# A change to a kernel

A Trainium2 kernel in Tile. Each change is traced through the code before it is run; then its result is given, and at the end why.

## The inputs

From the reference program:

~~~python
kernel_name = 'mk_gps_d2_gnn_r8_799b79'
~~~

The reference program's inputs, by name, type and shape:

~~~text
x: float32 [1250, 1024]
src: int32 [21250]
dst: int32 [21250]
L0_gnn_W: float32 [1024, 1024]
L0_gnn_b: float32 [1024]
L0_mix_Wq: float32 [1024, 1024]
L0_mix_bq: float32 [1024]
L0_mix_Wk: float32 [1024, 1024]
L0_mix_bk: float32 [1024]
L0_mix_Wv: float32 [1024, 1024]
L0_mix_bv: float32 [1024]
L0_mix_Wo: float32 [1024, 1024]
L0_mix_bo: float32 [1024]
L0_mix_projection: float32 [16, 256, 64]
L0_ffn_router_gate: float32 [1024, 8]
L0_ffn_gate_w: float32 [8, 1024, 512]
L0_ffn_up_w: float32 [8, 1024, 512]
L0_ffn_down_w: float32 [8, 512, 1024]
L1_gnn_W_self0: float32 [1024, 1024]
L1_gnn_W_neigh0: float32 [1024, 1024]
L1_gnn_b0: float32 [1024]
L1_gnn_W_self1: float32 [1024, 1024]
L1_gnn_W_neigh1: float32 [1024, 1024]
L1_gnn_b1: float32 [1024]
L1_mix_Wq: float32 [1024, 1024]
L1_mix_bq: float32 [1024]
L1_mix_Wk: float32 [1024, 1024]
L1_mix_bk: float32 [1024]
L1_mix_Wv: float32 [1024, 1024]
L1_mix_bv: float32 [1024]
L1_mix_Wo: float32 [1024, 1024]
L1_mix_bo: float32 [1024]
L1_mix_P: float32 [16, 64, 64]
L1_ffn_w12: float32 [8, 512, 1024]
L1_ffn_w3: float32 [8, 1024, 256]
L1_ffn_gate_w: float32 [8, 1024]
~~~

## The kernel

This version passes the check below. Parts that the changes do not touch are left out, as marked.

~~~python
from contextlib import ExitStack
from itertools import islice
from types import SimpleNamespace
import concourse.bass as bass
import concourse.tile as tile
from concourse import mybir
from concourse.masks import make_identity
from concourse._compat import with_exitstack
F32 = mybir.dt.float32
F32R = mybir.dt.float32r
F16 = mybir.dt.float16
BF16 = mybir.dt.bfloat16
I32 = mybir.dt.int32
U32 = mybir.dt.uint32
AF = mybir.ActivationFunctionType
OP = mybir.AluOpType
AX = mybir.AxisListType
PSUM = bass.MemoryType.PSUM
DRAM = bass.MemoryType.DRAM
P = 128
N = 1250
D = 1024
KB = D // P
T = 10
TS = [min(P, N - P * t) for t in range(T)]
TOK = [slice(P * t, P * t + TS[t]) for t in range(T)]
CHUNKS = [(0, 418), (418, 416), (834, 416)]
GROUPS = [(0, 4), (4, 8), (8, 10)]
NE = 21250
EC = NE // P
EB = 8
ADJ_D = P * 12210
HEADS = 16
F0 = 256
E = 8
I0 = 512
H1 = 256
CAP = 391
SLOTS = 392
WIDTHS = [224, 248, 272, 296, 320, 344, 368, 392]
B = 32
NI = 13
NG = 4
ROWS = NI * B
WAVES = [(0, 4), (4, 8), (8, 10)]
BLOCKS = 10
UC = 4
NU = 12
COLS = NU * UC
COUNTS = [P * (c + 1) for c in range(UC)]
WIDTHS1 = [64, 128, 192, 256, 320, 384, 448, 512]
LN_EPS = 1e-5
EXACT = 4096.0
@with_exitstack
def tile_gps(ctx: ExitStack, tc: tile.TileContext, a: dict, out: bass.AP):
    nc = tc.nc
    const = ctx.enter_context(tc.tile_pool(name="const", bufs=1))
    e = SimpleNamespace(
        wpool=ctx.enter_context(tc.tile_pool(name="weights", bufs=3)),
        small=ctx.enter_context(tc.tile_pool(name="small", bufs=3)),
        psum=ctx.enter_context(tc.tile_pool(name="psum", bufs=8, space=PSUM)))
    dram = ctx.enter_context(tc.tile_pool(name="dram", bufs=1, space=DRAM))
    ctx.enter_context(nc.allow_low_precision(reason="0/1 matrices are exact in bf16, edge counts in float32r"))
    e.ident = const.tile([P, P], F32, name="ident")
    make_identity(nc, e.ident)
    e.eps_t = const.tile([P, 1], F32, name="eps_t")
    nc.vector.memset(e.eps_t, LN_EPS)
    e.iota8 = const.tile([P, T, E], F32, name="iota8")
    nc.gpsimd.iota(e.iota8, pattern=[[0, T], [1, E]], base=0, channel_multiplier=0,
                   allow_small_or_imprecise_dtypes=True)
    e.ones_r = const.tile([P, P], F32R, name="ones_r")
    nc.vector.tensor_scalar(e.ones_r, e.ident, 0.0, 1.0, op0=OP.mult, op1=OP.add)
    e.ones = e.ones_r.bitcast(F32)
    e.dinv = const.tile([P, T], F32, name="dinv")
    e.minv = const.tile([P, T], F32, name="minv")
    e.many = const.tile([1, 1], I32, name="many")
    e.x1n_d = dram.tile([N + 1, D], F32, name="x1n_d")
    e.y_d = dram.tile([E * ROWS + 1, D], F32, name="y_d")
    e.slot_of = const.tile([P, T, 2], I32, name="slot_of")
    e.wts = const.tile([P, T, 2], F32, name="wts")
    e.adj_d = [dram.tile([ADJ_D, 1], F32, name=f"adj{i}_d") for i in range(2)]
    e.key_d = dram.tile([EC + 1, P], F32, name="key_d")
    e.x3n_d = dram.tile([N, D], F32, name="x3n_d")
    e.res_d = [dram.tile([N, D], F32, name=f"res{i}_d") for i in range(4)]
# ... lines 85 to 88 left out
def network(tc: tile.TileContext, a: dict, out: bass.AP, env: SimpleNamespace, exact: bool):
# ... lines 90 to 94 left out
    AGG = F32 if exact else F32R
    turn = [0]
    def evac(dst, src):
        turn[0] += 1
        if turn[0] % 2:
            nc.scalar.copy(dst, src)
        else:
            nc.vector.tensor_copy(dst, src)
    def bank(name):
        return psum.tile([P, 512], F32, name=name, tag="bank")
    def load_w(src, c0, name, rows=D, queue=None):
        w = wpool.tile([P, rows // P, 512], F32, name=name, tag="w")
        (queue or nc.sync).dma_start(w, src[:, c0:c0 + 512].rearrange("(k p) f -> p k f", p=P))
        return w
    def bcast(pool, src, c0, n, name, **kw):
        b = pool.tile([P, n], F32, name=name, **kw)
        nc.sync.dma_start(b, bass.AP(tensor=src.tensor, offset=src.offset + c0, ap=[[0, P], [1, n]]))
        return b
    def layernorm(dst, x, ts, last_on_act=False):
        st = small.tile([P, 2, 6], F32, name="st")
        for j in range(2):
            nc.vector.bn_stats(st[:ts, j, :], x[:, j * 512:(j + 1) * 512])
        mv = small.tile([P, 2], F32, name="mv")
        nc.vector.bn_aggr(mv[:ts], st[:ts].rearrange("p a b -> p (a b)"))
        sd = small.tile([P, 1], F32, name="sd")
        nc.scalar.activation(sd[:ts], mv[:ts, 1:2], AF.Sqrt, bias=eps_t[:ts])
        rs = small.tile([P, 1], F32, name="rs")
        nc.vector.reciprocal(rs[:ts], sd[:ts])
        if last_on_act:
            mm = small.tile([P, 1], F32, name="mm")
# ... lines 125 to 128 left out
    def transpose_rows(dst, src, t, nblk):
        ts = TS[t]
        for b0 in range(0, nblk, 4):
            pt = bank("pt")
            for b in range(4):
                nc.tensor.transpose(pt[:, b * P:b * P + ts], src[:, (b0 + b) * P:(b0 + b + 1) * P], ident[:ts, :ts])
            evac(dst[:, b0:b0 + 4, TOK[t]], pt.rearrange("p (b q) -> p b q", b=4)[:, :, :ts])
    def rows_of(xT, t, w, name, nk=KB, cols=512):
        pr = bank(name)
        for k in range(nk):
            nc.tensor.matmul(pr[:TS[t], :cols], xT[:, k, TOK[t]], w[:, k, :], start=(k == 0), stop=(k == nk - 1))
        return pr
    def parts_of(pool, shape, name):
        return [pool.tile(shape, AGG, name=name + half) for half in (("",) if exact else ("_hi", "_lo"))]
    def split(parts, src, scale=None):
        if scale is None:
            nc.scalar.copy(parts[0], src)
        else:
            nc.scalar.activation(parts[0], src, AF.Copy, scale=scale)
        if not exact:
            if scale is None:
                nc.vector.tensor_sub(parts[1], src, parts[0].bitcast(F32))
            else:
                nc.vector.scalar_tensor_tensor(parts[1], src, scale, parts[0].bitcast(F32), op0=OP.mult,
                                               op1=OP.subtract)
    def residual(pool, i, t, cols, bias):
        xr = pool.tile([P, 512], F32, name="xr", bufs=3)
        nc.sync.dma_start(xr[:TS[t]], (a["x"] if i is None else env.res_d[i])[TOK[t], cols])
        nc.gpsimd.tensor_add(xr[:TS[t]], xr[:TS[t]], bias[:TS[t]])
        return xr
    def by_width(n, widths, work):
        if len(widths) == 1:
            return work(widths[0])
        m = len(widths) // 2
        with tc.If(n <= widths[m - 1]) as cmp:
            by_width(n, widths[:m], work)
        with cmp.Else():
            by_width(n, widths[m:], work)
    s_x0 = ExitStack()
    xT = s_x0.enter_context(tc.tile_pool(name="x0T", bufs=1)).tile([P, KB, N], F32, name="x0T")
    w0 = load_w(a["L0_mix_Wk"], 0, "wk", queue=nc.scalar), load_w(a["L0_mix_Wv"], 0, "wv", queue=nc.scalar)
    def first_rows(lnp, t):
        ts = TS[t]
        xt = lnp.tile([P, D], F32, name="xt")
        nc.sync.dma_start(xt[:ts], a["x"][TOK[t], :])
        xn = lnp.tile([P, D], F32, name="xn")
        layernorm(xn[:ts], xt[:ts], ts)
        transpose_rows(xT, xn[:ts], t, KB)
    def edge_keys(edp, ew, enp):
        ezero = enp.tile([P, 407], F32, name="ezero")
# ... lines 179 to 183 left out
        for j, name in enumerate(("src", "dst")):
            ei = enp.tile([P, EC + 1], I32, name=name + "_i")
# ... lines 186 to 191 left out
            ef = enp.tile([P, EC + 1], F32, name=name + "_f")
            nc.vector.tensor_copy(ef, ei)
            ends.append(ef)
        key = edp.tile([P, EC + 1], F32, name="key")
        nc.vector.scalar_tensor_tensor(key, ends[0], float(N), ends[1], op0=OP.mult, op1=OP.add)
        for c0 in range(0, EC + 1, P):
# ... lines 198 to 200 left out
            kt = ew.tile([P, P], F32, name="keyT")
# ... lines 202 to 204 left out
    def edge_blocks(edp, ew, key):
        spare = edp.tile([P, 1], F32, name="spare")
        nc.gpsimd.iota(spare, pattern=[[0, 1]], base=N * N, channel_multiplier=1, allow_small_or_imprecise_dtypes=True)
        weight = edp.tile([P, P], F32, name="weight")
# ... lines 209 to 211 left out
        cnt = edp.tile([P, EC + 1], F32, name="cnt")
        dup = edp.tile([P, EC + 1], F32, name="dup")
        cell = edp.tile([P, EC + 1], I32, name="cell")
        for b0 in range(0, EC + 1, EB):
            n = min(EB, EC + 1 - b0)
            bs = slice(b0, b0 + n)
            row = ew.tile([P, EB, P], F32, name="keyrow")
            nc.sync.dma_start(row[:, :n, :].rearrange("p c q -> p (c q)"),
                              bass.AP(tensor=key_d.tensor, offset=key_d.offset + b0 * P, ap=[[0, P], [1, n * P]]))
            for c in range(n):
                e = b0 + c
                eq = ew.tile([P, P], BF16, name="eq")
# ... lines 224 to 226 left out
            off = ew.tile([P, EB], F32, name="off")[:, :n]
# ... lines 228 to 236 left out
    def normalized_heads(pool, w, b, dstT, before=lambda t: None):
        ready = None
        for t in range(T):
# ... lines 240 to 244 left out
            q = pool.tile([P, 512], F32, name="q")
            ready = q
            nc.vector.tensor_add(q[:ts], pr[:ts], b[:ts])
            sq = pool.tile([P, 512], F32, name="sq")
            nc.scalar.activation(sq[:ts], q[:ts], AF.Square)
            nr = small.tile([P, 8], F32, name="nr")
# ... lines 251 to 253 left out
            rn = small.tile([P, 8], F32, name="rn")
            nc.vector.reciprocal(rn[:ts], nr[:ts])
            nc.vector.tensor_mul(q[:ts].rearrange("p (h d) -> p h d", h=8), q[:ts].rearrange("p (h d) -> p h d", h=8),
                                 rn[:ts].unsqueeze(2).to_broadcast([ts, 8, 64]))
        return lambda: transpose_rows(dstT, ready[:TS[T - 1]], T - 1, 4)
    s_at0 = ExitStack()
    with tc.tile_pool(name="edges", bufs=1, side="right") as edp, \
            tc.tile_pool(name="mix0", bufs=1, side="right") as mp, \
            tc.tile_pool(name="mix0w", bufs=2, side="right") as mw:
        projT = mp.tile([P, HEADS // 2, F0], F32, name="projT")
        nc.scalar.dma_start(projT, a["L0_mix_projection"])
        kv = mp.tile([P, HEADS, 2, 65], F32, name="kv")
        with tc.tile_pool(name="mix0k", bufs=1, side="right") as kp, ExitStack() as s_edges:
            blocks = iter(())
            for half in range(2):
# ... lines 269 to 272 left out
                knT = kp.tile([P, 4, N], F32, name="knT")
                v = kp.tile([P, T, 8, 65], F32, name="v")
                nc.gpsimd.memset(v[:, :, :, 64:65], 1.0)
                if half == 0:
                    with tc.tile_pool(name="ln0", bufs=2) as lnp:
                        last = normalized_heads(mw, wk, bk, knT, before=lambda t: first_rows(lnp, t))
                else:
                    last = normalized_heads(mw, wk, bk, knT, before=lambda t: next(blocks, None))
                for t in range(T):
                    next(blocks, None)
# ... lines 283 to 288 left out
                def key_features(pair, j):
# ... lines 290 to 296 left out
                    for hh in range(2):
                        kf = kfs[2 * pair + hh, j] = kp.tile([P, 2, F0], F32, name=f"kf{hh}", bufs=6 + 2 * hh)
# ... lines 299 to 303 left out
                nj = T // 2
                coming = iter([(pair, j) for pair in range(4) for j in range(nj)])
                for h in range(8):
                    next(blocks, None)
                    for j in range(nj):
                        for step in islice(coming, nj if h + j == 0 else (h * nj + j + 1) % 2):
                            key_features(*step)
                        if j == 0:
# ... lines 312 to 320 left out
                if half == 0 and not exact:
                    ew = s_edges.enter_context(tc.tile_pool(name="edgew", bufs=2))
                    with tc.tile_pool(name="ends", bufs=1) as enp:
                        blocks = edge_blocks(edp, ew, edge_keys(edp, ew, enp))
        attnT = s_at0.enter_context(tc.tile_pool(name="attn0T", bufs=1)).tile([P, KB, N], F32, name="attn0T")
        with tc.tile_pool(name="mix0q", bufs=1, side="right") as qp:
            for half in range(2):
                wq = load_w(a["L0_mix_Wq"], half * 512, "wq")
                bq = bcast(mw, a["L0_mix_bq"], half * 512, 512, "bqk")
                qnT = qp.tile([P, 4, N], F32, name="qnT")
# ... lines 331 to 333 left out
                def features(u):
# ... lines 335 to 337 left out
                    qf = feats[u] = qp.tile([P, 2, 2, 512], F32, name="qf", bufs=2)
# ... lines 339 to 346 left out
                def attend(u):
# ... lines 348 to 351 left out
                    if g == 0:
                        ats[pair] = qp.tile([P, T, P], F32, name="at", bufs=2)
                    at = ats[pair]
                    for hh in range(2):
# ... lines 356 to 361 left out
                        for i0, i1 in ([(0, 4)] if n == 512 else [(0, 1), (1, 2)]):
                            ts = TS[t0 + i0]
                            den = small.tile([P, 4], F32, name="den")
# ... lines 365 to 368 left out
                def turned(pair):
                    at = ats.pop(pair)
                    for t0, t1 in GROUPS:
                        pt = bank("pat")
                        for i, t in enumerate(range(t0, t1)):
                            nc.tensor.transpose(pt[:, i * P:i * P + TS[t]], at[:TS[t], t, :], ident[:TS[t], :TS[t]])
                        n = sum(TS[t0:t1])
                        nc.scalar.copy(attnT[:, half * 4 + pair, t0 * P:t0 * P + n], pt[:, :n])
                last = normalized_heads(mw, wq, bq, qnT, before=lambda t: features(0) if t == T - 1 else None)
                for u in range(len(units)):
                    if u == 1:
# ... lines 380 to 387 left out
    adj = s_adj.enter_context(tc.tile_pool(name="adj", bufs=1, side="right")).tile([P, T, N], AGG, name="adj")
    with tc.tile_pool(name="wo0", bufs=1) as bp:
        tables = [d[0:N * N, :].rearrange("(s d) o -> s (d o)", d=N) for d in adj_d]
        most = bp.tile([P, T], F32, name="most")
        nc.vector.memset(most, 0.0)
        for s in range(T):
            for c0 in (0, N // 2):
                cols = slice(c0, c0 + N // 2)
                two = []
                for i in range(2):
                    two.append(bp.tile([P, N // 2], F32, name=f"table{i}", bufs=2))
# ... lines 399 to 410 left out
        if not exact:
            most1 = bp.tile([P, 1], F32, name="most1")
# ... lines 413 to 418 left out
    if not exact:
        with tc.tile_pool(name="deg", bufs=1) as dp:
            degs = dp.tile([2, N], F32, name="degs")
# ... lines 422 to 439 left out
    def loops(op):
        for s in range(T):
            own = adj[:TS[s], s, TOK[s]]
            nc.gpsimd.tensor_tensor(own, own.bitcast(F32), ident[:TS[s], :TS[s]], op=op)
    def aggregate(pa, by_node, parts, to, t0=None):
        for s in range(T):
            for i, part in enumerate(parts):
                edges = adj[:TS[s], s, to]
                feats = part[:TS[s], s, :] if by_node else part[:TS[s], s, t0]
                nc.tensor.matmul(pa, edges if by_node else feats, feats if by_node else edges,
                                 start=(s == 0 and i == 0), stop=(s == T - 1 and i == len(parts) - 1))
    def top2(pool, vals, nt):
        mx = pool.tile([P, nt, E], F32, name="mx")
        ix = pool.tile([P, nt, E], U32, name="ix")
# ... lines 454 to 456 left out
        ixf = pool.tile([P, nt, 2], F32, name="ixf")
        nc.vector.tensor_copy(ixf, ix[:, :, 0:2])
        oh = pool.tile([P, 2, nt, E], F32, name="oh")
# ... lines 460 to 463 left out
    def weigh(pool, oh, w, nt, name):
        g = pool.tile([P, nt, E], F32, name=name)
        g2 = pool.tile([P, nt, E], F32, name=name + "2")
        nc.vector.tensor_mul(g, oh[:, 0], w[:, :, 0:1].to_broadcast([P, nt, E]))
        nc.vector.tensor_mul(g2, oh[:, 1], w[:, :, 1:2].to_broadcast([P, nt, E]))
        nc.vector.tensor_add(g, g, g2)
        return g
    loops(OP.add)
    s_gcn, s_route, s_table = ExitStack(), ExitStack(), ExitStack()
    gp = s_gcn.enter_context(tc.tile_pool(name="gcn", bufs=1, side="right"))
    gw = s_gcn.enter_context(tc.tile_pool(name="gcnw", bufs=2, side="right"))
    def gcn_features(half):
        w = load_w(a["L0_gnn_W"], half * 512, "wgcn")
        b = bcast(gp, a["L0_gnn_b"], half * 512, 512, "bgcn")
        hn = parts_of(gp, [P, T, 512], "hn")
        for t in range(T):
            pr = rows_of(xT, t, w, "ph")
            split([h[:TS[t], t, :] for h in hn], pr[:TS[t]], dinv[:TS[t], t:t + 1])
        return hn, b
    def gcn_rows(t, hn, b, x, spread=False):
        pg = bank("pg")
        aggregate(pg[:TS[t]], True, hn, TOK[t])
        r = gw.tile([P, 512], F32, name="rgcn")
        nc.vector.scalar_tensor_tensor(r[:TS[t]], pg[:TS[t]], dinv[:TS[t], t:t + 1], b[:TS[t]],
                                       op0=OP.mult, op1=OP.add)
        if spread:
            nc.scalar.activation(r[:TS[t]], r[:TS[t]], AF.Relu)
            nc.gpsimd.tensor_add(x, r[:TS[t]], x)
        else:
            nc.vector.scalar_tensor_tensor(x, r[:TS[t]], 0.0, x, op0=OP.max, op1=OP.add)
    hn, b = gcn_features(0)
    for t in range(T):
        xr = gw.tile([P, 512], F32, name="xrg", bufs=3)
# ... lines 497 to 501 left out
    rp = s_route.enter_context(tc.tile_pool(name="route0", bufs=1))
    idx = rp.tile([P, E * NG], I32, name="idx")
    idx_q = rp.tile([P, 4, E * NG], I32, name="idx_q")
    taken = rp.tile([1, E], I32, name="taken")
    with tc.tile_pool(name="route0a", bufs=1) as ra, tc.tile_pool(name="route0w", bufs=2) as rw:
        zero = ra.tile([P, KB], F32, name="zero")
# ... lines 508 to 510 left out
        token = ra.tile([P, T, 2], F32, name="token")
        nc.gpsimd.iota(token, pattern=[[P, T], [0, 2]], base=1, channel_multiplier=1,
                       allow_small_or_imprecise_dtypes=True)
        slots = ra.tile([P, P], F32, name="slots")
        nc.gpsimd.iota(slots, pattern=[[1, P]], base=0, channel_multiplier=0, allow_small_or_imprecise_dtypes=True)
        quarter = ra.tile([P, 1], F32, name="quarter")
        for j in range(4):
            nc.vector.memset(quarter[j * B:(j + 1) * B], float(j))
        before = ra.tile([P, P], BF16, name="before")
# ... lines 520 to 522 left out
        rg = ra.tile([P, KB, E], F32, name="rg")
        nc.sync.dma_start(rg, a["L0_ffn_router_gate"].rearrange("(k p) e -> p k e", p=P))
        lg = ra.tile([P, T, E], F32, name="lg")
        nc.vector.memset(lg, 0.0)
        wts = env.wts
        expert = ra.tile([P, T, 2], F32, name="expert")
        g2 = ra.tile([P, T, 40], F32, name="g2")
        nc.vector.memset(g2, 0.0)
        oh2 = ra.tile([P, 2, T, 40], F32, name="oh2")
        nc.vector.memset(oh2, 0.0)
        gT = ra.tile([40, N], F32R, name="gT")
        ohT = ra.tile([40, 2, N], F32R, name="ohT")
        count = ra.tile([P, T, 2, 6], F32, name="count")
        nc.vector.memset(count, 0.0)
        counted = {}
        power = ra.tile([P, 1], F32, name="power")
        def normalise(t, xt):
            ts = TS[t]
            xn = rw.tile([P, D], F32, name="xn1")
            layernorm(xn[:ts], xt[:ts], ts, last_on_act=t < T - 1)
            if t == T - 1:
                tc.keep_in_program_order(nc.scalar.activation(power, eps_t, AF.Exp))
            nc.sync.dma_start(x1n_d[TOK[t], :], xn[:ts])
            return xn
        def logits(t, xn):
            ts = TS[t]
            xnt = rw.tile([P, KB, P], F32, name="xnt")
# ... lines 550 to 559 left out
        def choose(t0, t1):
            nt, tt = t1 - t0, slice(t0, t1)
            l = lg[:, tt, :]
            m = rw.tile([P, nt], F32, name="m")
# ... lines 564 to 571 left out
            den = rw.tile([P, nt], F32, name="dentop")
# ... lines 573 to 577 left out
            gr = rw.tile([P, nt, E], F32R, name="gr")
# ... lines 579 to 584 left out
        def turn_over(t0, t1):
            n = sum(TS[t0:t1])
            for src, dst in ((g2, gT), (oh2[:, 0], ohT[:, 0]), (oh2[:, 1], ohT[:, 1])):
                pt = bank("ptg")
                for i, t in enumerate(range(t0, t1)):
                    nc.tensor.transpose(pt[:40, i * P:i * P + TS[t]], src[:TS[t], t, :], ident[:TS[t], :TS[t]])
                nc.scalar.copy(dst[:, t0 * P:t0 * P + n], pt[:40, :n])
        def add_count(t, k, row, mask=None, op=None):
            n = row.shape[1]
            c = counted[t, k] = counted.get((t, k), -1) + 1
            junk = rw.tile([P, 512], BF16, name="junk")
            if mask is None:
                nc.vector.tensor_scalar(junk[:TS[t], :n], row, wts[:TS[t], t, k:k + 1], None, op0=op, op1=OP.add,
                                        accum_out=count[:TS[t], t, k, c:c + 1])
            else:
                nc.vector.scalar_tensor_tensor(junk[:TS[t], :n], row, wts[:TS[t], t, k:k + 1], mask, op0=OP.is_equal,
                                               op1=OP.mult, accum_out=count[:TS[t], t, k, c:c + 1])
# ... lines 602 to 615 left out
        def rank(wave):
            t0, t1 = WAVES[wave]
            for k in range(2):
                for t in range(t0):
                    compare(t, k, t0, t1)
                for t in range(t0, t1):
                    for w0, w1 in WAVES[:wave + 1]:
                        compare(t, k, w0, w1)
        ready, chosen = [], []
        for t in range(T + 2):
            if t < T:
                xt = rw.tile([P, D], F32, name="xt1", bufs=3)
# ... lines 628 to 630 left out
                nc.sync.dma_start(env.res_d[1][TOK[t], 512:], xt[:TS[t], 512:])
                ready.append(normalise(t, xt))
            if 0 < t <= T:
                logits(t - 1, ready[t - 1])
                for wave, (t0, t1) in enumerate(WAVES):
                    if t1 == t:
                        choose(t0, t1)
                        chosen.append((wave, t))
            while chosen and (chosen[0][1] < t - 1 or t == T + 1):
                wave = chosen.pop(0)[0]
# ... lines 641 to 643 left out
        tb = s_table.enter_context(tc.tile_pool(name="table", bufs=1, side="right"))
        spread = tb.tile([P, 4, P], F32, name="spread")
        nc.gpsimd.iota(spread.rearrange("p i (j r) -> p i j r", r=B), pattern=[[-B, 4], [0, 4], [-1, B]], base=0,
                       channel_multiplier=1, allow_small_or_imprecise_dtypes=True)
        above = ra.tile([P, T, 2], F32, name="above")
        nc.vector.tensor_reduce(above, count, AX.X, OP.add)
        keep = ra.tile([P, T, 2], F32, name="keep")
        nc.vector.tensor_scalar(keep, above, CAP - 0.5, None, op0=OP.is_gt)
        grp = ra.tile([P, T, 2], F32, name="grp")
# ... lines 653 to 655 left out
        place = ra.tile([P, T, 2], F32, name="place")
# ... lines 657 to 659 left out
        hit = tb.tile([P, T, 2, E * NG], F32, name="hit")
        nc.vector.tensor_tensor(hit, slots[:, :E * NG].unsqueeze(1).unsqueeze(1).to_broadcast([P, T, 2, E * NG]),
                                grp.unsqueeze(3).to_broadcast([P, T, 2, E * NG]), op=OP.is_equal)
        what = tb.tile([P, T, 2, E * NG], F32R, name="what")
        nc.vector.tensor_mul(what, hit, token.unsqueeze(3).to_broadcast([P, T, 2, E * NG]))
        at = tb.tile([P, T, 2, P], F32R, name="at_slot")
# ... lines 666 to 673 left out
        spread_r = tb.tile([P, 4, P], F32R, name="spread_r")
        nc.vector.tensor_scalar(spread_r, spread, 0.0, None, op0=OP.is_equal)
        row = ra.tile([P, E * NG], F32R, name="row")
        lone = ra.tile([P, E * NG], F32, name="lone")
# ... lines 678 to 680 left out
        full = ra.tile([P, E * NG], F32R, name="full")
# ... lines 682 to 684 left out
        took = ra.tile([1, E], F32, name="took")
# ... lines 686 to 690 left out
        four = ra.tile([P, 4, E * NG], F32, name="four")
# ... lines 692 to 694 left out
        nc.vector.scalar_tensor_tensor(above, expert, float(ROWS), above, op0=OP.mult, op1=OP.add)
# ... lines 696 to 701 left out
    rows1 = s_rows.enter_context(tc.tile_pool(name="rows1", bufs=3, side="right"))
    loops(OP.subtract)
    with s_route:
        quarters = x1n_d.rearrange("n (j f) -> (n j) f", j=4)
        with tc.tile_pool(name="moe0", bufs=1) as mp:
            def first_columns():
                xeT = mp.tile([P, KB, ROWS], F32, name="xeT", bufs=2)
                room = [mp.tile([P, NI, B, KB], F32, name=n).rearrange("p i c b -> p (i c b)") for n in ("xq", "ye")]
                for g in range(NG):
# ... lines 711 to 715 left out
                    for b0 in (0, 4):
                        pt = bank("pte")
                        for b in range(4):
                            nc.tensor.transpose(pt[:, b * P:b * P + n], xe[:n, b0 + b::KB], ident[:n, :n])
                        evac(xeT[:, b0:b0 + 4, g * P:g * P + n], pt.rearrange("p (b q) -> p b q", b=4)[:, :, :n])
                return xeT
            def rows_for(e):
                xq = mp.tile([P, NI, B, KB], F32, name="xq")
                for i in range(NI):
                    g = e * NG + i // 4
                    nc.gpsimd.indirect_dma_start(
                        out=xq[:, i].rearrange("p c b -> p (c b)"), out_offset=None, in_=quarters,
                        in_offset=bass.IndirectOffsetOnAxis(ap=idx_q[:, i % 4, g:g + 1], axis=0))
                return xq
            def columns(xq):
                xeT = mp.tile([P, KB, ROWS], F32, name="xeT", bufs=2)
                for i0 in range(0, NI, 4):
                    i1 = min(i0 + 4, NI)
                    nc.vector.transpose(xeT.rearrange("p b (i r) -> p i b r", r=B)[:, i0:i1],
                                        xq[:, i0:i1].rearrange("p i c b -> p i b c"))
                return xeT
            def weights(e):
                wg, wu = (wpool.tile([P, KB, I0], F32, name=n, tag="w") for n in ("wg", "wu"))
                for w, name in ((wg, "gate"), (wu, "up")):
                    nc.sync.dma_start(w, a[f"L0_ffn_{name}_w"][e].rearrange("(p k) f -> p k f", k=KB))
                wd = mp.tile([P, I0 // P, D], F32, name="wd")
                load = (nc.sync if e else nc.scalar).dma_start(wd, a["L0_ffn_down_w"][e].rearrange("(k p) f -> p k f", p=P))
                if e == 0:
                    tc.keep_in_program_order(load)
                return wg, wu, wd
            xeT = first_columns()
            ws = weights(0)
            number = [nc.values_load(taken[0:1, e:e + 1], min_val=0, max_val=CAP) for e in range(E)]
            for e in range(E):
                wg, wu, wd = ws
                hT = mp.tile([P, I0 // P, SLOTS], F32, name="hT")
                if e + 1 < E:
                    xq = rows_for(e + 1)
                for i in range(I0 // P):
                    ic = slice(i * P, (i + 1) * P)
                    pg, pu = bank("pgate"), bank("pup")
                    sg = mp.tile([P, SLOTS], F32, name="sg", bufs=2)
                    def product(p, w, n):
                        for k in range(KB):
                            nc.tensor.matmul(p[:, :n], w[:, k, ic], xeT[:, k, :n], start=(k == 0), stop=(k == KB - 1))
                    def gate(n):
                        product(pg, wg, n)
                        nc.scalar.activation(sg[:, :n], pg[:, :n], AF.Silu)
                    def up(n):
                        product(pu, wu, n)
                        nc.vector.tensor_mul(hT[:, i, :n], sg[:, :n], pu[:, :n])
                    by_width(number[e], WIDTHS, gate)
                    by_width(number[e], WIDTHS, up)
                    if i == 1:
                        wdb = mp.tile([P, I0 // P, KB, P], F32, name="wdb")
                        for j in range(I0 // P):
                            nc.scalar.copy(wdb[:, j], wd[:, j].rearrange("p (q b) -> p b q", b=KB))
                if e + 1 < E:
                    xeT = columns(xq)
                ye = mp.tile([P, NI, B, KB], F32, name="ye")
                for b0 in range(0, KB, 2):
                    pys = [bank("py") for _ in range(2)]
                    def down(n):
                        for b, py in enumerate(pys, b0):
                            for i in range(I0 // P):
                                nc.tensor.matmul(py[:, :n], wdb[:, i, b, :], hT[:, i, :n],
                                                 start=(i == 0), stop=(i == I0 // P - 1))
                            nc.vector.memset(py[:, n:ROWS], 0.0)
                            nc.vector.transpose(ye[:, :, :, b], py[:, :ROWS].rearrange("p (i r) -> p i r", r=B))
                    by_width(number[e], WIDTHS, down)
                for j in range(4):
                    (nc.sync if e == E - 1 and j % 2 else nc.scalar).dma_start(
                        env.y_d[e * ROWS:(e + 1) * ROWS, j * KB * B:(j + 1) * KB * B].rearrange("(i r) f -> r i f", r=B),
                        ye[j * B:(j + 1) * B].rearrange("p i c b -> p i (c b)"))
                if e + 1 < E:
                    ws = weights(e + 1)
    root = small.tile([P, 1], F32, name="root")
    tc.keep_in_program_order(nc.scalar.activation(root, eps_t, AF.Sqrt))
    s_moe = ExitStack()
    mp1 = s_moe.enter_context(tc.tile_pool(name="route1", bufs=1))
    gw = mp1.tile([P, KB, E], F32, name="gw")
    nc.sync.dma_start(gw, a["L1_ffn_gate_w"].rearrange("(k p) e -> p k e", p=P))
    sc = mp1.tile([P, T, E], F32, name="sc")
    nc.vector.memset(sc, 0.0)
    s_pick = ExitStack()
    pk = s_pick.enter_context(tc.tile_pool(name="pick1", bufs=1))
    oh = pk.tile([P, 2, T, E], F32, name="oh1")
    wts = pk.tile([P, 2, T], F32, name="wts1")
    both = pk.tile([P, T, E], BF16, name="both")
    so_far = pk.tile([P, T, E], BF16, name="so_far")
    nc.vector.memset(so_far[:, 0, :], 0.0)
    s_x1 = ExitStack()
    xT = s_x1.enter_context(tc.tile_pool(name="x1T", bufs=1)).tile([P, KB, N], F32, name="x1T")
    with tc.tile_pool(name="mix1", bufs=1) as mp:
        projT = mp.tile([P, KB, P], F32, name="proj1")
# ... lines 811 to 813 left out
        kv = mp.tile([P, KB, P], F32, name="kv1")
        nc.vector.memset(kv, 0.0)
        bqT = mp.tile([P, KB], F32, name="bqT")
        nc.sync.dma_start(bqT, a["L1_mix_bq"])
        bkT = mp.tile([P, KB], F32, name="bkT")
        nc.sync.dma_start(bkT, a["L1_mix_bk"])
        def heads_T(pool, w, b, half, pair):
            qT = pool.tile([P, N], F32, name="qT")
            for c0, n in CHUNKS:
                pq = bank("pqT")
                for k in range(KB):
                    nc.tensor.matmul(pq[:, :n], w[:, k, pair * P:(pair + 1) * P], xT[:, k, c0:c0 + n],
                                     start=(k == 0), stop=(k == KB - 1))
                nc.scalar.activation(qT[:, c0:c0 + n], pq[:, :n], AF.Identity,
                                     bias=b[:, half * 4 + pair:half * 4 + pair + 1])
            return qT
        with tc.tile_pool(name="mix1k", bufs=1) as kp:
            for half in range(2):
# ... lines 832 to 837 left out
                v = kp.tile([P, T, 512], F32, name="v1")
                s_ln = ExitStack()
                if half == 0:
                    lnp = s_ln.enter_context(tc.tile_pool(name="ln1", bufs=2))
                for t in range(T):
                    if half == 0:
                        ts = TS[t]
                        xt = rows1.tile([P, D], F32, name="xt2")
# ... lines 846 to 849 left out
                        for k in range(2):
                            yt = lnp.tile([P, D], F32, name=f"yt{k}")
# ... lines 852 to 865 left out
                kq = s_k.enter_context(tc.tile_pool(name="mix1h", bufs=2))
                for pair in range(4):
                    hp = half * 4 + pair
                    kT = heads_T(kq, wk, bkT, half, pair)
                    kf = kq.tile([P, T, P], F32, name="kf1")
# ... lines 871 to 888 left out
        with tc.tile_pool(name="attn1T", bufs=1) as ap_:
            attnT = ap_.tile([P, KB, N], F32, name="attn1T")
            with tc.tile_pool(name="mix1q", bufs=2) as qp:
                for half in range(2):
                    wq = load_w(a["L1_mix_Wq"], half * 512, "wq1")
                    for pair in range(4):
                        hp = half * 4 + pair
                        qT = heads_T(qp, wq, bqT, half, pair)
                        qfs = [qp.tile([P, 418], F32, name="qf1", bufs=4) for _ in CHUNKS]
# ... lines 898 to 905 left out
            with tc.tile_pool(name="wo1", bufs=1) as bp:
# ... lines 907 to 916 left out
    h1T = s_sage.enter_context(tc.tile_pool(name="h1T", bufs=1, side="right")).tile([P, KB, N], F32, name="h1T")
    with tc.tile_pool(name="sage0", bufs=1) as sp, tc.tile_pool(name="sage0w", bufs=2) as sw:
        b0T = sp.tile([P, KB], F32, name="b0T")
        nc.sync.dma_start(b0T, a["L1_gnn_b0"])
        mrow = sp.tile([P, N], F32, name="mrow")
        for t0, t1 in GROUPS:
            n = sum(TS[t0:t1])
            pm = bank("pmrow")
            for i, t in enumerate(range(t0, t1)):
                diag = sw.tile([P, P], F32, name="diag")
# ... lines 927 to 931 left out
        for half in range(2):
            wn = load_w(a["L1_gnn_W_neigh0"], half * 512, "wn")
            w = load_w(a["L1_gnn_W_self0"], half * 512, "ws")
            for quarter in range(2):
                q0 = quarter * 256
# ... lines 937 to 940 left out
                for f in range(2):
                    fb = half * 4 + quarter * 2 + f
                    for c0, n in CHUNKS:
# ... lines 944 to 948 left out
                        sm = sw.tile([P, 418], F32, name="sm", bufs=1)
# ... lines 950 to 953 left out
    def logits1(t, xn):
        ts = TS[t]
        xnt = pw.tile([P, KB, P], F32, name="xnt1", bufs=1)
        for b0 in (0, 4):
            pt = bank("pt3")
            for b in range(4):
                nc.tensor.transpose(pt[:, b * P:b * P + ts], xn[:ts, (b0 + b) * P:(b0 + b + 1) * P], ident[:ts, :ts])
            evac(xnt[:, b0:b0 + 4, :ts], pt.rearrange("p (b q) -> p b q", b=4)[:, :, :ts])
        pl = bank("psc")
        for k in range(KB):
            nc.tensor.matmul(pl[:ts, :E], xnt[:, k, :ts], gw[:, k, :], start=(k == 0), stop=(k == KB - 1))
        nc.vector.tensor_copy(sc[:ts, t, :], pl[:ts, :E])
    def choose1(t0, t1):
# ... lines 967 to 969 left out
        pr2 = pw.tile([P, nt, 2], F32, name="pr2")
        nc.vector.tensor_sub(pr2, mx[:, :, 0:2], mx[:, :, 0:1].to_broadcast([P, nt, 2]))
        nc.scalar.activation(pr2, pr2, AF.Exp)
        den = pw.tile([P, nt], F32, name="den1")
# ... lines 974 to 979 left out
    with tc.tile_pool(name="sage1", bufs=1) as sp, tc.tile_pool(name="pick1w", bufs=2) as pw:
        for half in range(2):
            cols = slice(half * 512, (half + 1) * 512)
            wn = load_w(a["L1_gnn_W_neigh1"], half * 512, "wn")
            w = load_w(a["L1_gnn_W_self1"], half * 512, "ws")
            b = bcast(sp, a["L1_gnn_b1"], half * 512, 512, "b1")
            pn = parts_of(sp, [P, T, 512], "pn")
# ... lines 987 to 989 left out
            if half:
                rows = wpool.tile([P, 4, D], F32, name="rows", tag="w")
# ... lines 992 to 1019 left out
    mp2 = s_moe.enter_context(tc.tile_pool(name="units1", bufs=1, side="right"))
    idx = mp2.tile([P, UC], I32, name="idx1")
    idx_q = mp2.tile([P, UC, COLS], I32, name="idx_q1")
    idx_s = mp2.tile([P, COLS], I32, name="idx_s1")
    gate = mp2.tile([P, COLS], F32, name="gate1")
    unit_e = mp2.tile([1, NU], I32, name="unit_e")
    taken = mp2.tile([1, NU], I32, name="taken1")
    with tc.tile_pool(name="cells", bufs=1) as cp:
        order = cp.tile([P, P], BF16, name="order")
# ... lines 1029 to 1031 left out
        ones_b = cp.tile([P, P], BF16, name="ones_b")
        nc.vector.memset(ones_b, 1.0)
        token1 = cp.tile([P, T], F32, name="token_1")
        nc.gpsimd.iota(token1, pattern=[[P, T]], base=1, channel_multiplier=1, allow_small_or_imprecise_dtypes=True)
        count = cp.tile([P, P], F32, name="count1")
        nc.gpsimd.iota(count, pattern=[[1, P]], base=0, channel_multiplier=0, allow_small_or_imprecise_dtypes=True)
        spread = cp.tile([P, 4, P], F32, name="spread1")
        nc.gpsimd.iota(spread.rearrange("p i (j r) -> p i j r", r=B), pattern=[[-B, 4], [0, 4], [-1, B]], base=0,
                       channel_multiplier=1, allow_small_or_imprecise_dtypes=True)
        spread_r = cp.tile([P, 4, P], F32R, name="spread1_r")
        nc.vector.tensor_scalar(spread_r, spread, 0.0, None, op0=OP.is_equal)
        quarter = cp.tile([P, 1], F32, name="quarter1")
        for j in range(4):
            nc.vector.memset(quarter[j * B:(j + 1) * B], float(j))
        steps = cp.tile([P, BLOCKS], F32, name="steps")
        nc.vector.tensor_scalar(steps, count[:, :BLOCKS], float(P), 0.5, op0=OP.mult, op1=OP.add)
        full = cp.tile([P, BLOCKS - 1], F32, name="full1")
        nc.vector.tensor_scalar(full, count[:, :BLOCKS - 1], float(P), P - 0.5, op0=OP.mult, op1=OP.add)
        run = [cp.tile([P, 16], F32, name=f"run{i}") for i in range(2)]
# ... lines 1051 to 1061 left out
        ahead = cp.tile([P, T, E], F32, name="ahead")
# ... lines 1063 to 1065 left out
        pick = cp.tile([P, 2, T, E], F32, name="pick")
        nc.vector.tensor_mul(pick, oh, ahead.unsqueeze(1).to_broadcast([P, 2, T, E]))
        rank = cp.tile([P, 2, T], F32, name="rank")
        nc.vector.tensor_reduce(rank, pick, AX.X, OP.add)
        over = cp.tile([P, 2, T, BLOCKS - 1], F32, name="over")
        nc.vector.tensor_tensor(over, rank.unsqueeze(3).to_broadcast([P, 2, T, BLOCKS - 1]),
                                full.unsqueeze(1).unsqueeze(1).to_broadcast([P, 2, T, BLOCKS - 1]), op=OP.is_gt)
        block = cp.tile([P, 2, T], F32, name="block")
        nc.vector.tensor_reduce(block, over, AX.X, OP.add)
        pos = cp.tile([P, 2, T], F32, name="pos")
        nc.vector.scalar_tensor_tensor(pos, block, -float(P), rank, op0=OP.mult, op1=OP.add)
        blocks = cp.tile([P, E, BLOCKS], F32, name="blocks")
        nc.vector.tensor_tensor(blocks, pN[:, :E].unsqueeze(2).to_broadcast([P, E, BLOCKS]),
                                steps.unsqueeze(1).to_broadcast([P, E, BLOCKS]), op=OP.is_gt)
        nb = cp.tile([P, E], F32, name="nb")
        nc.vector.tensor_reduce(nb, blocks, AX.X, OP.add)
        more = cp.tile([P, E], F32, name="more")
# ... lines 1083 to 1088 left out
        of_unit = cp.tile([1, NU, E], F32, name="of_unit")
        nc.vector.tensor_tensor(of_unit, count[0:1, :NU].unsqueeze(2).to_broadcast([1, NU, E]),
                                run[1][0:1, 8:16].unsqueeze(1).to_broadcast([1, NU, E]), op=OP.is_ge)
        its = cp.tile([1, NU], F32, name="its")
        nc.vector.tensor_reduce(its, of_unit, AX.X, OP.add)
        nc.vector.tensor_scalar(unit_e, its, E - 1.0, None, op0=OP.min)
        per = cp.tile([P, 2, E], F32, name="per")
        each = cp.tile([P, E], F32, name="each")
# ... lines 1097 to 1100 left out
        mine = cp.tile([P, 2, 2, T], F32, name="mine")
        pick2 = cp.tile([P, 2, 2 * T, E], F32, name="pick2")
# ... lines 1103 to 1106 left out
        nth = cp.tile([P, 2, T], F32, name="nth")
        nc.vector.tensor_tensor(nth, rank, room, op=OP.is_ge)
        third = cp.tile([P, 2, T], F32, name="third")
# ... lines 1110 to 1115 left out
        w_hi = cp.tile([P, 2, T], F32R, name="w_hi")
        nc.vector.tensor_copy(w_hi, wts)
        w_lo = cp.tile([P, 2, T], F32, name="w_lo")
        nc.vector.tensor_sub(w_lo, wts, w_hi.bitcast(F32))
        at = cp.tile([P, 2, T, P], F32R, name="at_pos")
        hit = cp.tile([P, 2, T, COLS], F32, name="hit_cell")
        what = cp.tile([P, 2, T, 3, COLS], F32R, name="what1")
# ... lines 1123 to 1138 left out
        row = cp.tile([P, COLS], F32R, name="row1")
        nc.vector.tensor_scalar(row, pt[:, :COLS], -1.0, 0.0, op0=OP.add, op1=OP.max)
        nc.vector.tensor_copy(idx, row[:, :UC].bitcast(F32))
        used = cp.tile([P, COLS], F32R, name="used")
# ... lines 1143 to 1145 left out
        took = cp.tile([1, NU], F32, name="took1")
# ... lines 1147 to 1151 left out
        four = cp.tile([P, UC, COLS], F32, name="four1")
# ... lines 1153 to 1155 left out
        none = cp.tile([P, COLS], F32, name="none")
# ... lines 1157 to 1163 left out
    with tc.tile_pool(name="moe1", bufs=2) as ep:
        SP, ACT = mybir.EngineType.SP, mybir.EngineType.Activation
        def load_unit(w, which, queue):
            for part, name, order in ((w[0], "w12", "e (p k) f -> p (e k) f"), (w[1], "w3", "e (k p) f -> p (e k) f")):
                tc.keep_in_program_order(queue.dma_start(
                    part, a["L1_ffn_" + name][bass.ds(which, 1)].rearrange(order, p=P)))
        def places():
            return (wpool.tile([P, KB, 2 * H1], F32, name="w12", tag="w"),
                    ep.tile([P, H1 // P, D], F32, name="w3", bufs=3))
        def expert_of(u, engine):
            return nc.values_load(unit_e[0:1, u:u + 1], engines=(engine,), min_val=0, max_val=E - 1)
        ws = places()
        load_unit(ws, expert_of(0, SP), nc.sync)
        xe = ep.tile([P, UC, D], F32, name="xe1", bufs=1)
        for c in range(UC):
# ... lines 1179 to 1181 left out
        with tc.issue_after(whole.ins):
            number = [nc.values_load(taken[0:1, u:u + 1], min_val=0, max_val=UC * P) for u in range(NU)]
        queues = [(nc.sync, SP) if u > 2 else (nc.scalar, ACT) for u in range(NU)]
        which = [None] + [expert_of(u, queues[u][1]) for u in range(1, NU)]
        def when(u, work):
            if u < 5:
                return work()
            with tc.If(number[u] >= 1):
                work()
        xeT = ep.tile([P, KB, UC * P], F32, name="xeT1")
        for c in range(UC):
            for b0 in (0, 4):
                pt = bank("pte1")
                for b in range(4):
                    nc.tensor.transpose(pt[:, b * P:(b + 1) * P], xe[:, c, b0 + b::KB], ident)
                evac(xeT[:, b0:b0 + 4, c * P:(c + 1) * P], pt.rearrange("p (b q) -> p b q", b=4))
        def fetch(u):
            xq = ep.tile([P, UC * 4, B, KB], F32, name="xq1")
            def work(n):
                for i in range(n // B):
                    nc.gpsimd.indirect_dma_start(
                        out=xq[:, i].rearrange("p c b -> p (c b)"), out_offset=None, in_=quarters3,
                        in_offset=bass.IndirectOffsetOnAxis(
                            ap=idx_q[:, i % 4, u * UC + i // 4:u * UC + i // 4 + 1], axis=0))
            when(u, lambda: by_width(number[u], COUNTS, work))
            return xq
        def units_from(u, xeT, ws, coming):
            later = u + 1 < NU
            if u + 2 < NU:
                coming.append(fetch(u + 2))
            if later:
                xq = coming.pop(0)
                xeT2 = ep.tile([P, KB, UC * P], F32, name="xeT1")
                ws2 = places()
            w12, w3 = ws
            hT = ep.tile([P, H1 // P, UC * P], F32, name="h3T")
            def turn(n):
                for c in range(n // P):
                    i0, i1 = 4 * c, 4 * c + 4
                    nc.vector.transpose(xeT2.rearrange("p b (i r) -> p i b r", r=B)[:, i0:i1],
                                        xq[:, i0:i1].rearrange("p i c b -> p i b c"))
            def unit():
                if later:
                    when(u + 1, lambda: load_unit(ws2, which[u + 1], queues[u + 1][0]))
                for i in range(H1 // P):
                    p1, p2 = bank("p1"), bank("p2")
                    sg = ep.tile([P, UC * P], F32, name="sg1")
                    def product(p, off, n):
                        for k in range(KB):
                            nc.tensor.matmul(p[:, :n], w12[:, k, off + i * P:off + (i + 1) * P], xeT[:, k, :n],
                                             start=(k == 0), stop=(k == KB - 1))
                    def gate1(n):
                        product(p1, 0, n)
                        nc.scalar.activation(sg[:, :n], p1[:, :n], AF.Silu)
                    def up1(n):
                        product(p2, H1, n)
                        m = -(-n // P) * P
                        nc.vector.tensor_mul(hT[:, i, :n], sg[:, :n], p2[:, :n])
                        if n < m:
                            nc.vector.memset(hT[:, i, n:m], 0.0)
                    by_width(number[u], WIDTHS1, gate1)
                    by_width(number[u], WIDTHS1, up1)
                if later:
                    when(u + 1, lambda: by_width(number[u + 1], COUNTS, turn))
                def down(n):
                    sent = []
                    for c in range(n // P):
                        ye = ep.tile([P, D], F32, name="ye1", bufs=6)
                        own = gate[:, u * UC + c:u * UC + c + 1]
                        for half in range(2):
                            py = bank("py1")
                            for i in range(H1 // P):
                                nc.tensor.matmul(py, hT[:, i, c * P:(c + 1) * P], w3[:, i, half * 512:(half + 1) * 512],
                                                 start=(i == 0), stop=(i == H1 // P - 1))
                            if half:
                                nc.scalar.activation(ye[:, 512:], py, AF.Copy, scale=own)
                            else:
                                nc.vector.tensor_scalar(ye[:, :512], py, own, None, op0=OP.mult)
                        add = nc.gpsimd.indirect_dma_start(
                            out=out, out_offset=bass.IndirectOffsetOnAxis(
                                ap=idx_s[:, u * UC + c:u * UC + c + 1], axis=0),
                            in_=ye, in_offset=None, bounds_check=N - 1, oob_is_err=False, compute_op=OP.add)
                        for other in sent:
                            tc.declare_no_dep(add.ins, other.ins, reason="no token is twice at an expert")
                        sent.append(add)
                by_width(number[u], COUNTS, down)
                if later and u == NU - 2:
                    units_from(u + 1, xeT2, ws2, coming)
            when(u, unit)
            if later and not (u == NU - 2):
                units_from(u + 1, xeT2, ws2, coming)
        units_from(0, xeT, ws, [fetch(1)])
    s_moe.close()
def _columns(v):
    return v.reshape(KB, P).T
def _pairs(w):
    h, f, d = w.shape
    return w.reshape(h // 2, 2, f, d).transpose(1, 3, 0, 2).reshape(2 * d, h // 2, f)
_LAYOUT = {
    "L0_mix_projection": _pairs,
    "L1_mix_P": _pairs,
    "L1_mix_Wq": lambda w: w.T,
    "L1_mix_Wk": lambda w: w.T,
    "L1_mix_Wv": lambda w: w.T,
    "L1_mix_Wo": lambda w: w.T,
    "L1_mix_bq": _columns,
    "L1_mix_bk": _columns,
    "L1_gnn_b0": _columns,
    "L1_ffn_w12": lambda w: w.transpose(0, 2, 1),
    "L1_ffn_w3": lambda w: w.transpose(0, 2, 1),
    "L1_ffn_gate_w": lambda w: w.T,
}
def kernel(**inputs):
# ... lines 1295 to 1301 left out
    for name, v in inputs.items():
# ... lines 1303 to 1305 left out
        args[name] = nc.dram_tensor(f"in_{name}_dram", v.shape, _mybir.dt.from_np(v.dtype), kind="ExternalInput").ap()
    out = nc.dram_tensor("out_0_dram", (N, D), _mybir.dt.float32, kind="ExternalOutput").ap()
# ... lines 1308 to 1312 left out
~~~

## The check

Each version is built for the chip and then run in the instruction-level simulator with its race detector on. The run must end, and the outputs must be finite and agree with the reference within bounds. A version can fail by a data race, a semaphore race, a deadlock, NaN or inf, wrong values, a read of memory that it has not written, or a refusal by the build. The simulator fills memory that was never written with NaN and refuses most reads of bytes that still belong to an earlier tile. Tile gives a tile its slot at its first write; tiles of one tag take their slots in the order in which the code first writes them, while other ready work may be reordered; a deadlock over slots is found when the kernel is built. The race detector takes semaphore waits and drains, with what follows from them, as order. Queue order serves between TensorE's matmuls and transposes, except in the row-tile case below; on another engine it does not order a compute instruction's write after an earlier compute instruction's read, whatever the distance. It also counts as data races, when nothing orders them, two engines on one PSUM bank and 32-partition quadrant, reads included; two matmuls from different row tiles of one tiling mode into one bank and quadrant; and two Pool instructions in which different Q7 cores both read or both write the same 16 partitions, the cores being counted from each operand's start partition. A wait on an engine's compute instruction covers its earlier compute instructions. Most reads of SBUF or PSUM bytes last written under another tensor's name are refused, padding included.

## Change 1, to the kernel above

~~~diff
--- before.py
+++ after.py
@@ -1207,8 +1207,6 @@
             return xq
         def units_from(u, xeT, ws, coming):
             later = u + 1 < NU
-            if u + 2 < NU:
-                coming.append(fetch(u + 2))
             if later:
                 xq = coming.pop(0)
                 xeT2 = ep.tile([P, KB, UC * P], F32, name="xeT1")
@@ -1220,7 +1218,7 @@
                     i0, i1 = 4 * c, 4 * c + 4
                     nc.vector.transpose(xeT2.rearrange("p b (i r) -> p i b r", r=B)[:, i0:i1],
                                         xq[:, i0:i1].rearrange("p i c b -> p i b c"))
-            def unit():
+            def up_to_down():
                 if later:
                     when(u + 1, lambda: load_unit(ws2, which[u + 1], queues[u + 1][0]))
                 for i in range(H1 // P):
@@ -1241,8 +1239,12 @@
                             nc.vector.memset(hT[:, i, n:m], 0.0)
                     by_width(number[u], WIDTHS1, gate1)
                     by_width(number[u], WIDTHS1, up1)
-                if later:
-                    when(u + 1, lambda: by_width(number[u + 1], COUNTS, turn))
+            when(u, up_to_down)
+            if later:
+                when(u + 1, lambda: by_width(number[u + 1], COUNTS, turn))
+            if u + 3 < NU:
+                coming.append(fetch(u + 3))
+            def from_down():
                 def down(n):
                     sent = []
                     for c in range(n // P):
@@ -1267,10 +1269,10 @@
                 by_width(number[u], COUNTS, down)
                 if later and u == NU - 2:
                     units_from(u + 1, xeT2, ws2, coming)
-            when(u, unit)
+            when(u, from_down)
             if later and not (u == NU - 2):
                 units_from(u + 1, xeT2, ws2, coming)
-        units_from(0, xeT, ws, [fetch(1)])
+        units_from(0, xeT, ws, [fetch(1), fetch(2)])
     s_moe.close()
 def _columns(v):
     return v.reshape(KB, P).T
~~~

### Trace

1. Hunks, in diff order.
   - Hunk 1 drops `coming.append(fetch(u + 2))` from the head of `units_from`. It touches tag "xq1", `idx_q`, `number[u+2]` and the Pool queue.
   - Hunk 2 renames `unit` to `up_to_down`, which keeps the weight load, gate and up.
   - Hunk 3 closes that block with `when(u, up_to_down)`, moves the `turn` call outside unit u's If, adds `fetch(u + 3)` after it, and opens `from_down`. It touches xq1, xeT1 and h3T.
   - Hunk 4 calls `when(u, from_down)`.
   - Hunk 5 starts with `[fetch(1), fetch(2)]`.

2. Does the list hand each unit its own rows? At u=0 it is [1,2]: `coming.pop(0)` gives 1, then 3 is appended. At u=1 it is [2,3]: 2 is popped and 4 appended. At u=5 it is [6,7]: 6 is popped and 8 appended. At u=8 it is [9,10]: 9 is popped and 11 appended, since 8+3=11 < 12. At u=9 it is [10,11]: 10 is popped and nothing is appended. At u=10, 11 is popped. At u=11 `later` is false and nothing is popped. Each unit u+1 receives `fetch(u+1)`, and the list never runs empty.

3. Do three live xq1 tiles meet two slots? `ep` has `bufs=2` and "xq1" takes that default. fetch(1) takes slot 0 and fetch(2) slot 1. fetch(3) needs slot 0, and its holder xq(1) is last read by `turn` in u=0, through `nc.vector.transpose(... xq[:, i0:i1] ...)`. That call now stands directly before `coming.append(fetch(u + 3))`. The release therefore depends only on code before the new first write. In the middle, fetch(8) at u=5 follows turn of xq(6) while xq(7) holds the other slot. At the end, fetch(11) at u=8 follows turn of xq(9) while xq(10) is live. Had the fetch stood before the turn, the third tile would have waited on a later reader; the printed order prevents that.

4. Can a cycle form across engines? In the code, fetch(3) comes before the scatter-adds of unit 0. fetch(3) waits for Vector's turn(1), which waits for the gathers of fetch(1) and for a slot of xeT1. Those gathers were issued earlier on Pool. xeT1 has two slots, xeT(0) in one and xeT2 in the other, so turn(1) takes a free one. turn(2), in u=1, needs the slot of xeT(0), whose readers are the matmuls of unit 0, all earlier. Nothing in that chain waits for `down(0)` or its adds, so Pool standing at fetch(3) can only delay the adds. No cycle.

5. Gather overwrite against the transpose read: are they ordered? The gather DMA from Pool writes slot 0 after Vector reads it. These are different tiles of one tag, so the release of xq(1) depends on all its accessors and the first write of xq(3) waits on that release. The Trainium skill's "DMA: Bandwidth & Descriptors" says that any semaphore wait happens on the issuing sequencer before dispatch, so the gather cannot start ahead of it. The write-to-read direction, gathers to turn, is a dependency tracked on the xq tile and needs the full completion count. Both directions close.

6. Is h3T safe across the split? `hT = ep.tile(...)` is made outside both blocks, written by `nc.vector.tensor_mul(hT[:, i, :n], ...)` in the first and read by the down matmuls in the second. Both blocks test the same `number[u]`, or neither tests when u < 5. For a count of 130, WIDTHS1 gives n=192, m=256, and the memset fills 192 to 255. COUNTS gives n=256, two chunks, reading columns 0 to 255. For count 0 at u<5, n=64 and m=128, and down reads 128. For count 512, 512 is written and read. Nothing unwritten is read. A tile written in one If and read in another outer one is not a new form: xeT2 and ws2 already have it in the kernel above. hT(2) takes the slot of hT(0), last read in down(0), which comes before it.

7. Does taking `turn` out of unit u's If change which rows exist? For u+1 <= 4 it runs unconditionally, and so does its fetch. For u+1 >= 5 fetch and turn share the test `number[u+1] >= 1` and the same COUNTS choice: n=256 gives 8 gathers, i=0 to 7, and turn reads c=0,1, that is i0:i1 = 0:4 and 4:8. The read set equals the written set exactly. product(u+1) reads columns up to the WIDTHS1 width, at most the COUNTS width. If unit u were empty and turn still ran, it would read only gathered rows and write a private tile. The lines that fill `taken1` are partly left out, but the turn does not rest on their order.

8. Weights. `load_unit(ws2, which[u+1], ...)` remains at the head of the block, inside `when(u, ...)` and `when(u+1, ...)` as before. `places()` is called in the same order, with three "w" slots and three "w3" slots. w3 of unit u is read only in down, after the load for u+1. At most units u and u+1 are live there, which fits three. The load for u+2 comes after down(u) in code.

9. Last pair. At u=10, up_to_down runs, turn(11) follows, the fetch is skipped, then `from_down` runs down and calls `units_from(11, ...)` nested within it. There `later` is false, so neither `xeT2` nor `ws2` is evaluated, and `when(11, up_to_down)` and `when(11, from_down)` both run. The recursion ends. Closures take `xq`, `xeT2`, `hT` and `w3` from their own frame and are called at once.

10. PSUM and output. p1, p2 and py1 each stay within one block under the 8-slot "bank" tag, so the split keeps no bank live across it. Scatter-adds to `out`: `declare_no_dep` covers only the `sent` list of one `down`. Adds of different units keep their tracked order, and the gathers read `quarters3`, not `out`. Each gather brings the same rows to the same tile as before. Pool gains no compute instruction, only moved indirect DMAs whose index operands all start at partition 0, so no new pair of Q7 accesses arises here.

11. Space: no tile, tag or buffer count is added. The twelve `number` values are all loaded ahead of the loop in both versions, so moving their uses adds no load. Each added If repeats a test already used, and nesting around turn becomes one level shallower.

12. Weighing. The riskiest new access is the gather of fetch(u+3) into the slot of xq(u+1). It closes on the turn placed directly before the append, together with the release by tag. The second is hT across two Ifs, closed by identical conditions and the memset to m. No fault has been found; what stays open is how the builder treats the extra sibling Ifs. The forecast is a pass.

Verdict before the run: it passes the check (chance of passing: 90 in 100).

### Result

The version passed the check. It also gave the right result on a Trainium2 chip.

## Why change 1 passed

A near version deadlocked:

~~~text
DeadlockException: Deadlock detected!
Tile xq1_24643 (needed by I-24295, BassTileConditionalBlock from kernel.py::1189) is waiting for a slot of tag 'xq1' (without tag= or offset=, a tile's tag is its name) of pool 'moe1' (bufs=2); all of that tag's slots are held by xq1_23444, xq1_24043.
If the tiles on a line above must be live at the same time, raise bufs= for their tag or give some of them another tag.
  line 1308, in kernel: with _tile.TileContext(nc) as tc:
~~~

From that version to this one:

~~~diff
--- before.py
+++ after.py
@@ -1219,5 +1219,5 @@
                     nc.vector.transpose(xeT2.rearrange("p b (i r) -> p i b r", r=B)[:, i0:i1],
                                         xq[:, i0:i1].rearrange("p i c b -> p i b c"))
-            def unit():
+            def up_to_down():
                 if later:
                     when(u + 1, lambda: load_unit(ws2, which[u + 1], queues[u + 1][0]))
@@ -1240,8 +1240,10 @@
                     by_width(number[u], WIDTHS1, gate1)
                     by_width(number[u], WIDTHS1, up1)
-                if later:
-                    when(u + 1, lambda: by_width(number[u + 1], COUNTS, turn))
-                if u + 3 < NU:
-                    coming.append(fetch(u + 3))
+            when(u, up_to_down)
+            if later:
+                when(u + 1, lambda: by_width(number[u + 1], COUNTS, turn))
+            if u + 3 < NU:
+                coming.append(fetch(u + 3))
+            def from_down():
                 def down(n):
                     sent = []
@@ -1268,5 +1270,5 @@
                 if later and u == NU - 2:
                     units_from(u + 1, xeT2, ws2, coming)
-            when(u, unit)
+            when(u, from_down)
             if later and not (u == NU - 2):
                 units_from(u + 1, xeT2, ws2, coming)
~~~

The riskiest access is the first write of xq(u+3), whose slot still belongs to xq(u+1); "xq1" has two slots. For u < 5, `when` calls `work()` directly, so `turn` and the fetch are separate. From u = 5, `with tc.If(number[u] >= 1):` makes everything inside one scheduling unit.

The near version had `turn` and `coming.append(fetch(u + 3))`, in the same order, inside `unit`. At u = 5 the block needs a slot for xq(8), while xq(6) and xq(7) hold both. xq(6) is read by `turn` in that same block, so its release waits for the block's end, and the block waits for the release. The message matches: a `BassTileConditionalBlock` from the line of `when`'s If needs a tile while two hold tag 'xq1'. It prints no unit: the blocks of units 5, 6, 7 and 8 all have this form, and that the one reported is unit 5, the first of them, is inferred.

Here `when(u, up_to_down)` closes the block first. `turn` then has its own block under `number[u + 1]`, and the fetch another under `number[u + 3]`. The turn block can finish and release xq(u+1) before the fetch block asks for a slot. `from_down` follows separately; for u = 10 it holds unit 11, which fetches nothing. The rule comes from the message plus Tile's treatment of an If as a discrete unit.

The trace in hindsight. The forecast was right, but the deciding reason was incomplete. Step 3 found the right slot, yet said "the printed order prevents that"; the near version has the same order and deadlocks from u = 5. Step 12's "It closes on the turn placed directly before the append" falls short for the same reason: that order does not suffice, and from u = 5 the closing fact is that turn and fetch are in separate outer Ifs. Step 7 examined moving `turn` out only for which rows exist. Step 1 names "Hunk 5", but the diff has four hunks; both last edits are in the fourth. The hand-over of lists, the hT widths and the h3T slots recount correctly. The result settles step 12's doubt about sibling Ifs.

To carry over. When a prefetch moves next to the last read of the tile whose slot it reuses, and that tile was written before a runtime `tc.If`, check that this read and the new first write are not both inside that `tc.If`. For such a tile, order within the block does not free the slot, because the block is scheduled as one unit.
